# A change to a kernel

A Trainium2 kernel in raw Bass. Each change is traced through the code before it is run; then its result is given, and at the end why.

## The inputs

From the reference program:

~~~python
kernel_name = 'mk_gnn_resnorm_d4_gnn_r32_0ad430'
~~~

The reference program's inputs, by name, type and shape:

~~~text
x: float32 [3125, 128]
src: int32 [53125]
dst: int32 [53125]
edge_attr_20: float32 [53125, 20]
edge_attr_64: float32 [53125, 64]
edge_weight: float32 [53125]
L0_gnn_eps: float32 [4]
L0_gnn_W1: float32 [4, 32, 128]
L0_gnn_b1: float32 [4, 32]
L0_gnn_g1: float32 [4, 32]
L0_gnn_bt1: float32 [4, 32]
L0_gnn_W2: float32 [4, 32, 32]
L0_gnn_b2: float32 [4, 32]
L0_gnn_g2: float32 [4, 32]
L0_gnn_bt2: float32 [4, 32]
L0_gnn_W3: float32 [4, 128, 32]
L0_gnn_b3: float32 [4, 128]
L1_gnn_W1: float32 [128, 320]
L1_gnn_b1: float32 [128]
L1_gnn_W2: float32 [128, 128]
L1_gnn_b2: float32 [128]
L1_gnn_U1: float32 [128, 256]
L1_gnn_c1: float32 [128]
L1_gnn_U2: float32 [128, 128]
L1_gnn_c2: float32 [128]
L2_gnn_W1: float32 [3, 128, 256]
L2_gnn_W2: float32 [3, 256, 128]
L2_gnn_gamma: float32 [3, 256]
L2_gnn_beta: float32 [3, 256]
L2_gnn_t: float32 [3]
L3_gnn_W_in: float32 [128, 128]
L3_gnn_b_in: float32 [128]
L3_gnn_W_f: float32 [128, 20]
L3_gnn_b_f: float32 [128]
L3_gnn_W_out: float32 [128, 128]
L3_gnn_b_out: float32 [128]
~~~

## The kernel

This version passes the check below. Parts that the changes do not touch are left out, as marked.

~~~python
import numpy as np
import concourse.bass as bass
import concourse.mybir as mybir
from contextlib import ExitStack
F32, BF16, F16 = mybir.dt.float32, mybir.dt.bfloat16, mybir.dt.float16
I32, I16 = mybir.dt.int32, mybir.dt.int16
ALU = mybir.AluOpType
ACT = mybir.ActivationFunctionType
AX = mybir.AxisListType
N = 3125
E = 53125
D = 128
P = 125
# ... lines 14 to 18 left out
UH = 3
# ... lines 20 to 24 left out
PIECES = [(j, j * PW, min(PW, N - j * PW)) for j in range((N + PW - 1) // PW)]
NP = len(PIECES)
ACT_P = [0, 2, 4]
DVE_P = [1, 3, 5, 6]
GL, GH = 4, 32
# ... lines 30 to 33 left out
EPS_MSG = 1e-7
# ... lines 35 to 40 left out
NR = 4
assert NC < 256 * 256 and (NC + 2) // 3 < 256
class Steps:
    def __init__(self, eng, sem, base=0, apart=False):
        self.eng, self.sem, self.base, self.n, self.apart = eng, sem, base, 0, apart
    def __call__(self, ins):
        self.n += 1
        ins.then_inc(self.sem, 1)
        self.eng.wait_ge(self.sem, self.base + self.n)
        if self.apart:
            self.eng.nop(nofuse=True)
# ... lines 52 to 60 left out
def build(nc, a, out):
    ctx = ExitStack()
    with ctx, nc.allow_non_contiguous_dma(reason="small columns"):
        used, held = {}, []
        def sem(name):
            used[name] = used.get(name, 0) + 1
            held.append(nc.alloc_semaphore(f"{name}_{used[name]}"))
            return held[-1]
# ... lines 69 to 76 left out
        small = ctx.enter_context(nc.sbuf_tensor("small", [128, 1256], F32))
# ... lines 78 to 80 left out
        T = [work[:, k * N:(k + 1) * N] for k in range(4)]
# ... lines 82 to 106 left out
        self.nc, self.eng, self.top = nc, eng, NT * steps
# ... lines 108 to 110 left out
        return self.nc.s_assert_within(self.eng.snap(self.register, min_val=1, max_val=self.top), 1, self.top)
# ... lines 112 to 115 left out
def prepare(G, keep):
    nc, a, sem, work, ranges, ident, ps = (G[k] for k in ("nc", "a", "sem", "work", "ranges", "ident", "ps"))
# ... lines 118 to 123 left out
    table, tmp, fix, whole = w_(1, NR * NT), w_(1, NT), w_(1, NT), w_(1, NT, I32)
    first, steps_n = w_(1, NT), w_(1, NT)
# ... lines 126 to 131 left out
    before, rest = w_(P, P, BF16), w_(P, P, BF16)
    s_load, s_const, s_v = sem("indices_loaded"), sem("constants_ready"), sem("vector_step")
# ... lines 134 to 136 left out
    with nc.Block() as block:
        @block.sync
        def _(eng):
            eng.dma_start(raw_s, a["src_cols"][:, :]).then_inc(s_load, 16)
            eng.dma_start(raw_d, a["dst_cols"][:, :]).then_inc(s_load, 16)
            eng.dma_start(raw_r, a["weight_cols"][:, :]).then_inc(s_load, 16)
            eng.dma_start(rows_i, a["dst"].rearrange("(r c) -> r c", r=CR)).then_inc(s_load, 16)
# ... lines 144 to 187 left out
        def _(eng):
            step = Steps(eng, s_v)
            eng.wait_ge(s_load, 64)
# ... lines 191 to 222 left out
            eng.tensor_reduce(keys[:, NT:2 * NT], g3, axis=AX.X, op=ALU.max).then_inc(s_keys, 1)
# ... lines 224 to 233 left out
            def scan(k, h):
# ... lines 235 to 244 left out
                eng.scalar_tensor_tensor(chosen[k], hi, bin_id[:, bass.ds(h, 1)], place[k][:, 0:NC], ALU.is_equal,
                                         ALU.mult).then_inc(s_chosen, 1)
# ... lines 247 to 298 left out
def adjacency(G, keep):
    nc, a, sem, work, ranges, ident, ps, adj = (G[k] for k in
                                                ("nc", "a", "sem", "work", "ranges", "ident", "ps", "adj"))
# ... lines 302 to 308 left out
    s_ = Words(small)
# ... lines 310 to 370 left out
            def tile(w):
                if not first_of_all(w):
                    for g in range(4):
                        store(w, g)
                eng.wait_ge(s_tile, w + 1)
                for j in on_scalar:
                    _, c0, cw = PIECES[j]
                    eng.activation(counts[:, c0:c0 + cw], ps[0:P, j, 0:cw], ACT.Copy).then_inc(s_cs, 1)
# ... lines 379 to 397 left out
            def tile(w):
                start, count = load_range(nc, eng, ranges, R_ADJ, w, ASTEPS, AS)
                t = 0 if first_of_all(w) else passed.now()
                hots(w, at(start, 0), t, AS - 1)
                with eng.Fori(1, count) as i:
                    for k in range(AS):
                        hots(w, at(start, i), t + i, k)
                passed.add(count)
                if not (isinstance(w, int) and w == NT - 1):
                    begin, _ = load_range(nc, eng, ranges, R_ADJ, w + 1, ASTEPS, AS)
                    t = passed.now()
                    for k in range(AS - 1):
                        hots(w + 1, at(begin, 0), t, k)
                eng.wait_ge(s_tile, w + 1)
                for j in on_vector:
                    _, c0, cw = PIECES[j]
                    eng.tensor_copy(counts[:, c0:c0 + cw], ps[0:P, j, 0:cw]).then_inc(s_cv, 1)
# ... lines 415 to 426 left out
            def step(t, opens=None):
                for k in range(AS):
                    eng.wait_ge(s_hot[k], t + 1)
                    for j, c0, cw in PIECES:
                        if opens is not None and k == 0 and not first_of_all(opens):
                            if j in on_scalar:
                                eng.wait_ge(s_cs, (opens - 1) * len(on_scalar) + on_scalar.index(j) + 1)
                            else:
                                eng.wait_ge(s_cv, (opens - 1) * len(on_vector) + on_vector.index(j) + 1)
                        ins = eng.matmul(ps[0:P, j, 0:cw], dst_hot[k], src_hot[k][:, c0:c0 + cw],
                                         start=opens is not None and k == 0, stop=False, skip_group_check=True)
                    ins.then_inc(s_free[k], 1)
# ... lines 439 to 446 left out
            def tile(w):
                _, count = load_range(nc, eng, ranges, R_ADJ, w, ASTEPS, AS)
                before = 0 if first_of_all(w) else passed.now()
                step(before, opens=w)
                transposes(w, 0)
                step(before + 1)
                transposes(w, 1)
                with eng.Fori(2, count - 1) as i:
                    step(before + i)
                transposes(w, 2)
                step(before + count - 1)
                transposes(w, 3)
                passed.add(count)
                eng.matmul(ps[0:P, NP - 1, 0:1], zero16, zero16[:, 0:1], start=False, stop=True,
                           skip_group_check=True).then_inc(s_tile, 1)
# ... lines 462 to 468 left out
def gin(G):
    nc, a, sem, small, ident, ps, adj, T, deg_row = (
        G[k] for k in ("nc", "a", "sem", "small", "ident", "ps", "adj", "T", "deg_row"))
    s_ = Words(small)
# ... lines 473 to 478 left out
    stats, mv, sd, scale, shift, tmp = s_(GH, 6 * NP), s_(GH, 2), s_(GH, 1), s_(GH, 1), s_(GH, 1), s_(GH, 1)
# ... lines 480 to 484 left out
    X, S, zb, h = T[1], T[2], T[3][0:GH, :], T[2][0:GH, :]
    halves = [(0, 0, 16), (1, 16, NT)]
    s_load, s_merge, s_v, s_a = sem("weights_loaded"), sem("merge_ready"), sem("vector_step"), sem("scalar_step")
# ... lines 488 to 490 left out
    s_z = [sem("z1_ready"), sem("z2_ready")]
# ... lines 492 to 494 left out
    with nc.Block() as block:
        @block.sync
        def _(eng):
            for dst, src in ((T[0], a["x"]), (w1, a["gin_w1"]), (w2, a["gin_w2"]), (w3, a["gin_w3"]),
                             (b3, a["gin_b3"]),
                             (eps, a["gin_eps"].rearrange("(o l) -> o l", o=1).to_broadcast([D, GL]))):
                eng.dma_start(dst, src).then_inc(s_load, 16)
            for i, name in enumerate(("b1", "g1", "bt1", "b2", "g2", "bt2")):
                eng.dma_start(vec[:, i * GL:(i + 1) * GL], a["gin_" + name]).then_inc(s_load, 16)
        @block.vector
        def _(eng):
            once = Steps(eng, s_v)
# ... lines 507 to 511 left out
            eng.wait_ge(s_load, 192)
            once(eng.tensor_scalar(eps, eps, 1.0, None, ALU.add))
            for j in DVE_P:
                _, c0, cw = PIECES[j]
                eng.tensor_copy(X[:, c0:c0 + cw], T[0][:, c0:c0 + cw]).then_inc(s_xv, 1)
            first = once.n
            PER = 12
            with eng.Fori(0, GL) as l:
                step = Steps(eng, s_v, l * PER + first)
# ... lines 521 to 523 left out
                eng.tensor_scalar(w1e, w1[:, bass.ds(l * GH, GH)], eps[:, bass.ds(l, 1)], None, ALU.mult)
# ... lines 525 to 529 left out
                for b, s0, s1 in halves:
                    y = ps[0:P, b, 0:(s1 - s0) * GH].rearrange("p (s c) -> p s c", c=GH)
                    eng.wait_ge(s_hi, l * 2 + b + 1)
                    step(eng.tensor_tensor(rest[:, s0:s1, :], y, parts[:, s0:s1, 0:GH], ALU.subtract))
                    step(eng.tensor_copy(parts[:, s0:s1, GH:2 * GH], rest[:, s0:s1, :]))
                    eng.tensor_tensor(parts[:, s0:s1, 2 * GH:3 * GH], rest[:, s0:s1, :],
                                      parts[:, s0:s1, GH:2 * GH], ALU.subtract).then_inc(s_parts, 1)
                for i, j in enumerate(DVE_P):
                    _, c0, cw = PIECES[j]
                    eng.wait_ge(s_sum, l * NP + j + 1)
                    eng.tensor_copy(S[0:YW - 1, c0:c0 + cw], ps[0:YW - 1, j, 0:cw]).then_inc(s_sv, 1)
                for n in range(2):
                    for j, c0, cw in PIECES:
                        eng.wait_ge(s_zb[n], l * NP + j + 1)
# ... lines 544 to 549 left out
                    step(eng.tensor_tensor(scale, scale, vl[:, 3 * n + 1:3 * n + 2], ALU.mult))
                    step(eng.tensor_tensor(tmp, mv[:, 0:1], scale, ALU.mult))
                    eng.tensor_tensor(shift, vl[:, 3 * n + 2:3 * n + 3], tmp, ALU.subtract).then_inc(s_aff[n], 1)
                for j in DVE_P:
                    _, c0, cw = PIECES[j]
                    eng.wait_ge(s_x, l * NP + j + 1)
                    eng.tensor_scalar(X[:, c0:c0 + cw], ps[:, j, 0:cw], b3l, None, ALU.add).then_inc(s_xv, 1)
                assert step.n == PER, step.n
        @block.scalar
        def _(eng):
            eng.wait_ge(s_load, 192)
            for j in ACT_P:
                _, c0, cw = PIECES[j]
                eng.activation(X[:, c0:c0 + cw], T[0][:, c0:c0 + cw], ACT.Copy).then_inc(s_xa, 1)
            with eng.Fori(0, GL) as l:
# ... lines 565 to 569 left out
                for j in ACT_P:
                    _, c0, cw = PIECES[j]
                    eng.wait_ge(s_sum, l * NP + j + 1)
                    eng.activation(S[0:YW - 1, c0:c0 + cw], ps[0:YW - 1, j, 0:cw], ACT.Copy).then_inc(s_sa, 1)
                for n in range(2):
                    for j, c0, cw in PIECES:
                        eng.wait_ge(s_z[n], l * NP + j + 1)
# ... lines 577 to 584 left out
                for j in ACT_P:
                    _, c0, cw = PIECES[j]
                    eng.wait_ge(s_x, l * NP + j + 1)
                    eng.activation(X[:, c0:c0 + cw], ps[:, j, 0:cw], ACT.Identity, bias=b3l).then_inc(s_xa, 1)
        @block.tensor
        def _(eng):
            eng.wait_ge(s_merge, 1)
            with eng.Fori(0, GL) as l:
# ... lines 593 to 595 left out
                for b, s0, s1 in halves:
                    for s in range(s0, s1):
                        ins = eng.matmul(ps[0:P, b, (s - s0) * GH:(s - s0 + 1) * GH], X[:, s * P:(s + 1) * P], w1l,
# ... lines 599 to 601 left out
                def tile(s, start, last):
                    for j, c0, cw in PIECES:
                        if isinstance(s, int):
                            w, m = parts[:, s, 0:YW - 1], adj[:, s, c0:c0 + cw]
                        else:
                            w = parts[:, bass.ds(s, 1), 0:YW - 1].rearrange("p o c -> p (o c)")
                            m = adj[:, bass.ds(s, 1), c0:c0 + cw].rearrange("p o c -> p (o c)")
                        ins = eng.matmul(ps[0:YW - 1, j, 0:cw], w, m, start=start, stop=last, skip_group_check=True)
                        if last:
                            ins.then_inc(s_sum, 1)
# ... lines 612 to 615 left out
                for j, c0, cw in PIECES:
# ... lines 617 to 621 left out
                    eng.matmul(ps[0:GH, j, 0:cw], w1e, X[:, c0:c0 + cw], start=False, stop=True).then_inc(s_z[0], 1)
                for j, c0, cw in PIECES:
                    eng.wait_ge(s_h[0], l * NP + j + 1)
                    eng.nop(nofuse=True)
                    eng.matmul(ps[0:GH, j, 0:cw], w2l, h[:, c0:c0 + cw], start=True, stop=True).then_inc(s_z[1], 1)
                for j, c0, cw in PIECES:
                    eng.wait_ge(s_h[1], l * NP + j + 1)
                    eng.matmul(ps[:, j, 0:cw], w3l, h[:, c0:c0 + cw], start=True, stop=True).then_inc(s_x, 1)
def layernorm(G, save_degree=False):
    nc, sem, small, ident, ps, T, deg_row = (G[k] for k in ("nc", "sem", "small", "ident", "ps", "T", "deg_row"))
    s_ = Words(small)
    ones, epsc, inv = s_(D, D), s_(D, 1), s_(P, NT)
    groups = [(g, range(4 * g, min(NT, 4 * g + 4))) for g in range((NT + 3) // 4)]
    z, d, sq = T[1], T[2], T[3]
    s_const, s_z, s_mean, s_d, s_sq = (sem(n) for n in ("constants_ready", "residual_added", "mean_ready",
# ... lines 637 to 639 left out
    with nc.Block() as block:
# ... lines 641 to 646 left out
        def _(eng):
            eng.memset(epsc, EPS_LN)
            eng.memset(ones, 1.0 / D).then_inc(s_const, 1)
            for j, c0, cw in PIECES:
                eng.tensor_tensor(z[:, c0:c0 + cw], T[0][:, c0:c0 + cw], z[:, c0:c0 + cw], ALU.add).then_inc(s_z, 1)
            if save_degree:
                eng.wait_ge(s_deg, 16)
            for j, c0, cw in PIECES:
                eng.wait_ge(s_mean, j + 1)
                eng.tensor_tensor(d[:, c0:c0 + cw], z[:, c0:c0 + cw], ps[:, j, 0:cw], ALU.subtract).then_inc(s_d, 1)
            eng.wait_ge(s_sd, 1)
            eng.reciprocal(inv, inv).then_inc(s_inv, 1)
            for g, tiles in groups:
                c0, c1 = tiles[0] * P, (tiles[-1] + 1) * P
                eng.wait_ge(s_spread, g + 1)
                eng.tensor_tensor(T[0][:, c0:c1], d[:, c0:c1], ps[:, g, 0:c1 - c0], ALU.mult)
        @block.tensor
        def _(eng):
            eng.wait_ge(s_const, 1)
            for j, c0, cw in PIECES:
                eng.wait_ge(s_z, j + 1)
# ... lines 668 to 674 left out
            for g, tiles in groups:
                for i, s in enumerate(tiles):
# ... lines 677 to 698 left out
        before = passed.now()
# ... lines 700 to 704 left out
def edge_mlp(G):
    nc, a, sem, work, small, ranges, ident, ps, T, p_rows, deg_row, x_kept = (
        G[k] for k in ("nc", "a", "sem", "work", "small", "ranges", "ident", "ps", "T", "p_rows", "deg_row", "x_kept"))
    x, R = T[0], T[2]
    gathered = [T[0][0:P, h * UH * D:(h + 1) * UH * D] for h in range(2)]
    HALVES = range(2)
    q_rows = work[0:P, 4 * N - NT * D:4 * N].rearrange("p (s c) -> p s c", c=D)
    r_ = Words(work, N, 2 * N)
    src_i, dst_f = r_(P, NC + 1, I32), r_(P, NC + 1)
    row_ring = r_(P, US * D)
    rows = [row_ring[:, h * UH * D:(h + 1) * UH * D] for h in HALVES]
    stage = [T[2][0:P, g * 512:(g + 1) * 512] for g in range(5)] + [row_ring[:, 0:512], row_ring[:, 512:640]]
    hots = r_(P, US * P)
    hot = [hots[:, h * UH * P:(h + 1) * UH * P] for h in HALVES]
# ... lines 719 to 721 left out
    hot16 = [r_(P, UH * P, BF16) for _ in HALVES]
    q_part = [r_(P, D, BF16) for _ in range(3)]
    tile_lo, iota = r_(P, NT), r_(P, P)
    idx = [r_(P, UH, I32) for _ in HALVES]
    s_ = Words(small)
    attr = [s_(FE, UH * P) for _ in HALVES]
    zero = small[FE:FE + 1, UH * P:UH * P + D].bitcast(BF16)[:, 0:D]
    w1e = s_(FE, D)
    hot_t = [s_(P, UH * P, BF16) for _ in HALVES]
    groups = [(g, range(4 * g, min(NT, 4 * g + 4))) for g in range((NT + 3) // 4)]
    s_load, s_const, s_dst = sem("weights_loaded"), sem("constants_ready"), sem("dst_ready")
# ... lines 733 to 739 left out
    SUM, PROD = ps[:, 7, 0:P], [ps[0:P, h, 0:UH * D] for h in HALVES]
    TRANS = [ps[:, 2 + h, :].bitcast(BF16)[0:P, 0:UH * 128].rearrange("p (k e) -> p k e", e=128)[:, :, 0:P]
             for h in HALVES]
    ident16 = ident[:, :].bitcast(BF16).rearrange("p (c t) -> p c t", t=2)[0:P, 0:P, 1]
    with nc.Block() as block:
        @block.sync
        def _(eng):
            for dst, src in ((src_i[:, 0:NC], a["src_cols"]), (dst_i, a["dst_cols"]), (wa, a["mlp_w1a"]),
                             (wb, a["mlp_w1b"]),
                             (b1, a["mlp_b1"].rearrange("(o c) -> o c", o=1).to_broadcast([P, D]))):
                eng.dma_start(dst, src).then_inc(s_load, 16)
            eng.dma_start(x_kept[:, :], x).then_inc(s_kept, 16)
            p_view = p_rows.rearrange("(s p) c -> p s c", p=P)
            for g, tiles in groups:
                eng.wait_ge(s_p, g + 1)
                eng.dma_start(p_view[:, tiles[0]:tiles[-1] + 1, :],
# ... lines 756 to 758 left out
            eng.dma_start(w1e, a["mlp_w1e"]).then_inc(s_load, 16)
            def body(w, c, q, opens):
                for h in HALVES:
                    if not first_of_all(q):
                        eng.wait_ge(s_prod[h], q)
                    eng.dma_start(attr[h], a["edge_attr_64"][:, bass.ds((c + h * UH) * P, UH * P)]).then_inc(s_attr[h], 16)
            walk(nc, eng, ranges, R_DST, body, lambda q: None)
        @block.gpsimd
        def _(eng):
# ... lines 768 to 772 left out
            eng.wait_ge(s_load, 96)
            eng.wait_ge(s_prow, 16 * len(groups))
            eng.wait_ge(s_kept, 16)
            def body(w, c, q, opens):
                for h in HALVES:
# ... lines 778 to 780 left out
                    eng.tensor_copy(idx[h], src_i[:, bass.ds(c + h * UH, UH)]).then_inc(s_idx[h], 1)
                    eng.wait_ge(s_idx[h], q + 1)
                    eng.nop(nofuse=True)
                    for k in range(UH):
                        eng.indirect_dma_start(gathered[h][:, k * D:(k + 1) * D], None, p_rows[:, :],
                                               bass.IndirectOffsetOnAxis(ap=idx[h][:, k:k + 1], axis=0)
# ... lines 787 to 789 left out
        def _(eng):
            eng.wait_ge(s_load, 80)
            eng.tensor_copy(dst_f[:, 0:NC], dst_i).then_inc(s_dst, 1)
            for g, tiles in groups:
                n = len(tiles)
                eng.wait_ge(s_rows, g + 1)
                eng.tensor_tensor(q_rows[:, tiles[0]:tiles[-1] + 1, :],
# ... lines 797 to 802 left out
            def hots_of(w, c, q, h):
# ... lines 804 to 806 left out
                for k in range(UH):
                    ins = eng.tensor_scalar(hot16[h][:, k * P:(k + 1) * P], iota, tile_lo[:, bass.ds(w, 1)],
                                            dst_f[:, bass.ds(c + h * UH + k, 1)], ALU.add, ALU.is_equal)
                ins.then_inc(s_h16[h], 1)
            def add(n, h):
                eng.wait_ge(s_prod[h], n)
                eng.wait_ge(s_g[h], n * (16 * UH))
                if h == 1 or not isinstance(n, int):
                    eng.wait_ge(s_tot[h], n - 1 + h)
                eng.tensor_tensor(rows[h], PROD[h], gathered[h], ALU.add).then_inc(s_add[h], 1)
            def split(w, q):
# ... lines 818 to 822 left out
                for k in range(2):
                    eng.tensor_copy(q_part[k], rest).then_inc(s_split, 1)
                    eng.wait_ge(s_split, w * 4 + 2 * k + 1)
                    eng.tensor_tensor(rest, rest, q_part[k], ALU.subtract).then_inc(s_split, 1)
# ... lines 827 to 846 left out
        def _(eng):
            for g, tiles in groups:
                eng.wait_ge(s_rows, g + 1)
                eng.activation(stage[g], ps[0:P, g % 4, 0:len(tiles) * D], ACT.Copy).then_inc(s_p, 1)
# ... lines 851 to 859 left out
            def evacuate(w):
                eng.wait_ge(s_tile, w)
                at = nc.s_assert_within(w * P - P, 0, N - P) if not isinstance(w, int) else w * P - P
# ... lines 863 to 874 left out
        def _(eng):
            eng.wait_ge(s_load, 80)
            for g, tiles in groups:
# ... lines 878 to 880 left out
                for b, w in ((g % 4, wa), (4 + g % 4, wb)):
                    for i, s in enumerate(tiles):
# ... lines 883 to 888 left out
            eng.wait_ge(s_load, 96)
# ... lines 890 to 893 left out
            def products(q, h):
# ... lines 895 to 898 left out
                for k in range(UH):
# ... lines 900 to 904 left out
            def total(n, h):
                eng.wait_ge(s_h32[h], n)
                eng.wait_ge(s_relu[h], n)
                for k in range(UH):
# ... lines 909 to 911 left out
            def body(w, c, q, opens):
                for h in HALVES:
# ... lines 914 to 916 left out
                    for k in range(UH):
# ... lines 918 to 939 left out
    b2, c1, c2 = n_(1, D), n_(D, 1), n_(D, 1)
    deg, agg, out = T[3][0:1, :], T[1], T[1]
    s_load, s_back, s_m, s_mo = (sem(n) for n in ("weights_loaded", "x_back", "messages_ready", "messages_read_out"))
    s_u, s_uo, s_o = sem("hidden_ready"), sem("hidden_read_out"), sem("update_ready")
    with nc.Block() as block:
        @block.sync
        def _(eng):
            for dst, src in ((w2, a["mlp_w2"]), (u1a, a["mlp_u1a"]), (u1b, a["mlp_u1b"]), (u2, a["mlp_u2"]),
                             (b2, a["mlp_b2"].rearrange("(o c) -> o c", o=1)), (deg, deg_row),
                             (c1, a["mlp_c1"].rearrange("(c o) -> c o", o=1)),
                             (c2, a["mlp_c2"].rearrange("(c o) -> c o", o=1))):
                eng.dma_start(dst, src).then_inc(s_load, 16)
            eng.dma_start(x, x_kept[:, :]).then_inc(s_back, 16)
        @block.tensor
        def _(eng):
            eng.wait_ge(s_load, 128)
# ... lines 956 to 975 left out
        def _(eng):
            for j, c0, cw in PIECES:
                eng.wait_ge(s_u, j + 1)
                eng.activation(R[:, c0:c0 + cw], ps[:, j, 0:cw], ACT.Relu, bias=c1).then_inc(s_uo, 1)
def genconv(G):
    nc, a, sem, small, ranges, ident, ps, adj, T, x_kept = (
        G[k] for k in ("nc", "a", "sem", "small", "ranges", "ident", "ps", "adj", "T", "x_kept"))
# ... lines 983 to 985 left out
    s_ = Words(small)
    parts = [s_(P, 3 * D, BF16) for _ in range(2)]
    e = [s_(D, P) for _ in range(2)]
    m, rest = s_(D, P), s_(P, D)
# ... lines 990 to 999 stand in the diff
    s_z, s_e, s_m, s_f = sem("exponents_ready"), sem("exp_ready"), sem("message_ready"), sem("weighted_ready")
    s_tr, s_hi, s_rest, s_mid, s_parts = (sem(n) for n in ("transposed", "high_ready", "rest_ready", "middle_ready",
                                                           "parts_ready"))
    s_used, s_sum, s_dena, s_denv = (sem(n) for n in ("parts_used", "piece_summed", "den_by_scalar", "den_by_vector"))
    s_inv, s_num, s_agg, s_h = sem("den_step"), sem("sums_combined"), sem("aggregate_step"), sem("node_input_ready")
# ... lines 1005 to 1012 left out
    def tiles(eng, body):
        body(0, 0, True, False)
        with eng.Fori(0, 11) as i:
            body(i * 2 + 1, 1, False, False)
            body(i * 2 + 2, 0, False, False)
        body(23, 1, False, False)
        body(24, 0, False, True)
    def tile_cols(table, s):
        return table[:, s * P:(s + 1) * P] if isinstance(s, int) else table[:, bass.ds(s * P, P)]
    with nc.Block() as block:
        @block.sync
        def _(eng):
            eng.dma_start(t_all, a["agg_t"].rearrange("(o l) -> o l", o=1).to_broadcast([D, AL])).then_inc(s_t, 16)
            eng.dma_start(x_kept[:, :], T[0]).then_inc(s_saved, 16)
            with eng.Fori(0, AL) as l:
# ... lines 1028 to 1030 left out
                eng.wait_ge(s_h, (l + 1) * NP)
# ... lines 1032 to 1036 left out
        def _(eng):
            with eng.Fori(0, AL) as l:
# ... lines 1039 to 1048 left out
                with eng.Fori(0, count) as b:
                    r = before + b
                    def weighted(s, k, first, last):
# ... lines 1052 to 1054 left out
                        eng.tensor_tensor(e[k], e[k], m, ALU.mult).then_inc(s_f, 1)
                    tiles(eng, weighted)
        @block.vector
        def _(eng):
            once = Steps(eng, s_v)
            eng.memset(epsc, EPS_BN)
            once(eng.memset(before_f, 0.0))
# ... lines 1062 to 1085 stand in the diff
                step(eng.tensor_copy(shift_s, lim[:, 0:1]))
                eng.wait_ge(s_top, l + 1)
                step.apart = True
                bl = ranges[0:1, bass.ds(l * 2 + NT * R_BAND, 1)]
# ... lines 1090 to 1093 left out
                step.apart = False
                eng.wait_ge(s_band, l + 1)
                eng.nop(nofuse=True)
# ... lines 1097 to 1109 stand in the diff
                    def tile(q, s, k, last=False):
                        n = r * (2 * NT) + q * NT + s
                        eng.wait_ge(s_hi, n + 1)
                        if q == 1 and not last:
                            message(s + 1)
                        eng.tensor_tensor(rest, MISC, parts[k][:, 0:D], ALU.subtract).then_inc(s_rest, 1)
                        eng.wait_ge(s_rest, n + 1)
                        eng.tensor_copy(parts[k][:, D:2 * D], rest).then_inc(s_mid, 1)
                        eng.wait_ge(s_mid, n + 1)
                        eng.tensor_tensor(parts[k][:, 2 * D:3 * D], rest, parts[k][:, D:2 * D],
                                          ALU.subtract).then_inc(s_parts, 1)
                        eng.wait_ge(s_parts, n + 2)
                        eng.nop(nofuse=True)
                    def weights(i, c0, cw):
                        d, ac = den[:, bass.ds(c0, cw)], acc[:, bass.ds(c0, cw)]
                        ds_ = Steps(eng, s_inv, r * (4 * NT) + i * 4, apart=True)
                        ds_(eng.tensor_scalar(d, d, 1e-31, None, ALU.max))
# ... lines 1127 to 1133 stand in the diff
                        eng.tensor_copy(den[:, c0:c0 + cw], ps[:, j, 0:cw]).then_inc(s_denv, 1)
                    eng.wait_ge(s_denv, r * len(DVE_P) + len(DVE_P))
                    eng.wait_ge(s_dena, r * len(ACT_P) + len(ACT_P))
                    eng.wait_ge(s_acc, l + 1)
                    def tile_and_weights(s, k, first, last):
                        tile(1, s, k, last)
                        weights(s, s * P, P)
                    message(0)
                    tiles(eng, tile_and_weights)
                    for j, c0, cw in PIECES:
                        eng.wait_ge(s_sum, r * (2 * NP) + NP + j + 2)
                        d, ac = den[:, c0:c0 + cw], acc[:, c0:c0 + cw]
                        eng.tensor_tensor(d, ps[:, j, 0:cw], d, ALU.mult).then_inc(s_num, 1)
# ... lines 1147 to 1153 stand in the diff
                for k in range(2):
                    for j, c0, cw in PIECES:
                        eng.wait_ge(s_h1o, l * (2 * NP) + k * NP + j + 1)
# ... lines 1157 to 1163 left out
                    step(eng.tensor_tensor(sc, sc, vec[:, k:k + 1], ALU.mult))
                    step(eng.tensor_tensor(tmp, mv[:, 0:1], sc, ALU.mult))
                    eng.tensor_tensor(sh, vec[:, 2 + k:3 + k], tmp, ALU.subtract).then_inc(s_aff, 1)
                for j, c0, cw in PIECES:
                    if j in DVE_P:
                        eng.wait_ge(s_x, l * NP + j + 1)
                        eng.tensor_scalar(x[:, c0:c0 + cw], ps[:, j, 0:cw], 0.0, None, ALU.max).then_inc(s_xv, 1)
# ... lines 1171 to 1178 stand in the diff
        def _(eng):
            with eng.Fori(0, AL) as l:
                eng.wait_ge(s_band, l + 1)
                eng.nop(nofuse=True)
                count, before = bands(eng, l)
                with eng.Fori(0, count) as b:
# ... lines 1185 to 1191 stand in the diff
                        n = r * (2 * NT) + q * NT + s
                        if first:
                            eng.wait_ge(s_sum, (r * 2 + q) * NP + 1)
# ... lines 1195 to 1198 left out
                    for q in range(2):
                        exponential(q, 0, 0, True)
                        exponential(q, 1, 1, False)
                        def body(s, k, first, last):
                            high(q, s, k, first)
                            if not last and not (isinstance(s, int) and s >= 23):
                                exponential(q, s + 2, k, False)
                        tiles(eng, body)
                        if q == 0:
                            for j in ACT_P:
                                _, c0, cw = PIECES[j]
                                eng.wait_ge(s_sum, r * (2 * NP) + j + 2)
                                eng.activation(den[:, c0:c0 + cw], ps[:, j, 0:cw], ACT.Copy).then_inc(s_dena, 1)
                for k in range(2):
                    for j, c0, cw in PIECES:
                        eng.wait_ge(s_h1, l * (2 * NP) + k * NP + j + 1)
# ... lines 1215 to 1223 left out
                for j in ACT_P:
                    _, c0, cw = PIECES[j]
                    eng.wait_ge(s_x, l * NP + j + 1)
                    eng.activation(x[:, c0:c0 + cw], ps[:, j, 0:cw], ACT.Relu).then_inc(s_xa, 1)
        @block.tensor
        def _(eng):
# ... lines 1230 to 1232 left out
            with eng.Fori(0, AL) as l:
# ... lines 1234 to 1239 left out
                with eng.Fori(0, count) as b:
                    r = before + b
                    for q in range(2):
# ... lines 1243 to 1247 left out
                        def products(s, k, first, last):
                            n = r * (2 * NT) + q * NT + s
                            eng.wait_ge(s_parts, n + 2)
                            for i in range(3):
                                for j, c0, cw in PIECES:
                                    if first and i == 0:
                                        if q == 0 and j == 0:
                                            eng.wait_ge(s_num, r * NP + 1)
# ... lines 1256 to 1259 left out
                                    if isinstance(s, int):
# ... lines 1261 to 1263 left out
                                    ins = eng.matmul(ps[:, j, 0:cw], parts[k][:, i * D:(i + 1) * D], cols,
                                                     start=first and i == 0, stop=last and i == 2,
                                                     skip_group_check=True)
                                    if last and i == 2:
                                        ins.then_inc(s_sum, 1)
                            if not last:
                                ins.then_inc(s_used, 1)
                        transpose(0, 0)
                        def both(s, k, first, last):
                            if not last:
                                transpose(s + 1, 1 - k)
                            products(s, k, first, last)
                        tiles(eng, both)
                for k in range(2):
                    for j, c0, cw in PIECES:
                        if k == 0:
                            eng.wait_ge(s_h, l * NP + j + 1)
                            if j == 0:
                                eng.wait_ge(s_w1, l * 32 + 32)
                        else:
                            eng.wait_ge(s_h1o, l * (2 * NP) + j + 1)
# ... lines 1285 to 1287 left out
                for j, c0, cw in PIECES:
                    eng.wait_ge(s_r1, l * (2 * NP) + 2 * j + 2)
# ... lines 1290 to 1295 left out
def interaction(G):
    nc, a, sem, work, small, ranges, ident, ps, T, adj = (
        G[k] for k in ("nc", "a", "sem", "work", "small", "ranges", "ident", "ps", "T", "adj"))
    h_rows, edge_rows = G["h_rows"], G["edge_rows"]
    x, S = T[0], T[2]
    S_late = work[:, 2 * N - P:3 * N]
# ... lines 1302 to 1308 left out
    gathered, pre, soft, msg, hot = ([free(P, UH * n) for _ in HALVES] for n in (D, D, D, D, P))
    attr_t = [free(UH * ROW, P) for _ in HALVES]
    attr, rel, rcut = free(P, US * ROW), free(P, US), free(P, US)
    iota, tile_lo, idx = free(P, P), free(P, NT), [free(P, UH, I32) for _ in HALVES]
    b_in, zero, w_f = free(P, D), free(1, D, BF16), free(UH * ROW, UH * D)
    s_ = Words(small)
    w_in, w_out, b_out = s_(D, D), s_(D, D), s_(D, 1)
    LOADS = 5
    cuts = [i * (NC // LOADS) for i in range(LOADS + 1)]
    s_load, s_const, s_er, s_dst = sem("weights_loaded"), sem("constants_ready"), sem("edge_rows_loaded"), sem("dst_ready")
    s_rows, s_h, s_hrow, s_wz = sem("rows_ready"), sem("h_read_out"), sem("h_rows_written"), sem("weights_zeroed")
    s_st, s_rel, s_hot, s_agg = sem("attributes_staged"), sem("places_ready"), sem("hots_ready"), sem("edges_summed")
    s_idx, s_g, s_tr, s_at, s_prod, s_pre, s_min, s_exp, s_ln, s_soft, s_msg = (
        [sem(f"{n}_{h}") for h in "ab"] for n in (
            "index_ready", "rows_gathered", "transposed", "attributes_ready", "filter_product", "filter_read_out",
            "bounded", "exp_ready", "log_ready", "softplus_ready", "message_ready"))
    s_half, s_tile, s_ev = sem("half_ready"), sem("tile_summed"), sem("tile_read_out")
# ... lines 1326 to 1332 stand in the diff
        register = eng.alloc_register(f"steps_{nc.get_next_instruction_name()}")
        eng.reg_mov(register, 0)
        peeled = [b for b in (first, second) if b]
# ... lines 1336 to 1341 left out
                body(w, at(start, u), before + u)
            eng.reg_add(register, register, count)
        return eng.snap(register, min_val=1, max_val=NT * STEPS)
# ... lines 1345 to 1353 stand in the diff
                eng.dma_start(rows_t[:, c0 * ROW:c1 * ROW], er[:, c0 * ROW:c1 * ROW]).then_inc(s_er, 16)
            eng.wait_ge(s_wz, 1)
            for k in range(UH):
                cols = w_f[:, k * D:(k + 1) * D]
                eng.dma_start(cols[k * ROW:k * ROW + FR, :], a["int_w_f"]).then_inc(s_load, 16)
                eng.dma_start(cols[k * ROW + FR:k * ROW + FR + 1, :],
                              a["int_b_f"].rearrange("(o c) -> o c", o=1)).then_inc(s_load, 16)
            h_view = h_rows.rearrange("(s p) c -> p s c", p=P)
            for g, tiles in groups:
                eng.wait_ge(s_h, g + 1)
                eng.dma_start(h_view[:, tiles[0]:tiles[-1] + 1, :],
                              stage[g][:, 0:len(tiles) * D].rearrange("p (s c) -> p s c", c=D)).then_inc(s_hrow, 16)
            eng.wait_ge(s_hrow, 16 * len(groups))
        @block.gpsimd
        def _(eng):
# ... lines 1369 to 1382 left out
            for h in HALVES:
                for k in range(UH):
                    eng.indirect_dma_start(gathered[h][:, k * D:(k + 1) * D], None, G["p_rows"][:, :],
                                           bass.IndirectOffsetOnAxis(ap=idx[h][:, k:k + 1], axis=0)
# ... lines 1387 to 1389 left out
            def body(w, c, q):
                for h in HALVES:
                    eng.wait_ge(s_msg[h], q + 1)
                    eng.nop(nofuse=True)
                    eng.tensor_copy(idx[h], dst_i[:, bass.ds(c + h * UH, UH)]).then_inc(s_idx[h], 1)
                    eng.wait_ge(s_idx[h], q + 1)
                    eng.nop(nofuse=True)
                    for k in range(UH):
                        eng.indirect_dma_start(gathered[h][:, k * D:(k + 1) * D], None, h_rows[:, :],
                                               bass.IndirectOffsetOnAxis(ap=idx[h][:, k:k + 1], axis=0)
                                               ).then_inc(s_g[h], 16)
            units(eng, body)
        @block.vector
        def _(eng):
# ... lines 1404 to 1410 stand in the diff
                eng.tensor_tensor(stage[g][:, 0:n * D].rearrange("p (s c) -> p s c", c=D),
                                  ps[0:P, g % 4, 0:n * D].rearrange("p (s c) -> p s c", c=D),
                                  b_in.unsqueeze(1).to_broadcast([P, n, D]), ALU.add).then_inc(s_h, 1)
# ... lines 1414 to 1417 left out
            def hots(q):
                eng.wait_ge(s_agg, q + 1)
                for k in range(US):
                    ins = eng.tensor_scalar(hot[k // UH][:, k % UH * P:(k % UH + 1) * P], iota, rel[:, k:k + 1],
                                            rcut[:, k:k + 1], ALU.is_equal, ALU.mult)
                ins.then_inc(s_hot, 1)
            def message(q, h):
# ... lines 1425 to 1427 left out
                eng.wait_ge(s_g[h], (q + 1) * (16 * UH))
                eng.tensor_tensor(msg[h], soft[h], gathered[h], ALU.mult).then_inc(s_msg[h], 1)
            def body(w, c, q):
# ... lines 1431 to 1440 left out
                eng.tensor_scalar(rel, at3[:, :, SRC_C], tile_lo[:, bass.ds(w, 1)], None, ALU.subtract)
# ... lines 1442 to 1454 left out
        def _(eng):
# ... lines 1456 to 1459 left out
            def body(w, c, q, first=False):
# ... lines 1461 to 1470 left out
                if first:
                    evacuate(w)
            units(eng, body, lambda w, c, q: body(w, c, q, True))
# ... lines 1474 to 1480 stand in the diff
                for i, s in enumerate(tiles):
                    ins = eng.matmul(ps[0:P, g % 4, i * D:(i + 1) * D], x[:, s * P:(s + 1) * P], w_in,
                                     start=True, stop=True)
# ... lines 1484 to 1489 stand in the diff
                eng.matmul(SUM, zero, zero[:, 0:P], start=True, stop=False, skip_group_check=True)
            def closed():
                eng.matmul(SUM[:, 0:1], zero, zero[:, 0:1], start=False, stop=True,
                           skip_group_check=True).then_inc(s_tile, 1)
            def front(q):
                eng.wait_ge(s_st, q + 1)
                for h in HALVES:
                    eng.transpose(TRANS[h], attr[:, h * UH * ROW:(h + 1) * UH * ROW], ident[0:P, 0:P]).then_inc(s_tr[h], 1)
# ... lines 1498 to 1501 left out
            def totals(q):
                eng.wait_ge(s_hot, q + 1)
                for h in HALVES:
                    eng.wait_ge(s_msg[h], q + 1)
                    for k in range(UH):
                        ins = eng.matmul(SUM, msg[h][:, k * D:(k + 1) * D], hot[h][:, k * P:(k + 1) * P],
                                         start=False, stop=False, skip_group_check=True)
                ins.then_inc(s_agg, 1)
            def first(w, c, q):
# ... lines 1511 to 1523 left out
            q = units(eng, body, first, second)
# ... lines 1525 to 1528 left out
    b_low, e = s_(D, 1), T[1]
    with nc.Block() as block:
        @block.tensor
        def _(eng):
            for j, c0, cw in PIECES:
                eng.matmul(ps[:, j, 0:cw], w_out, S[:, c0:c0 + cw], start=True, stop=True).then_inc(s_o, 1)
# ... lines 1535 to 1543 left out
        def _(eng):
            eng.tensor_scalar(b_low, b_out, -LOG2, None, ALU.add).then_inc(s_b, 1)
            for j, c0, cw in PIECES:
                eng.wait_ge(s_o, j + 1)
                eng.tensor_scalar(e[:, c0:c0 + cw], ps[:, j, 0:cw], b_out, A_MAX, ALU.add, ALU.min).then_inc(s_m, 1)
# ... lines 1549 to 1554 left out
    nc, sem, T, out = G["nc"], G["sem"], G["T"], G["out"]
# ... lines 1556 to 1561 left out
def layout(inputs):
    i = {k: np.asarray(v) for k, v in inputs.items()}
    cols = lambda v: v.reshape(NC, P).T
    spare = lambda v: np.concatenate([v, np.zeros((v.shape[0], (STEPS * US - NC) * P), v.dtype)], axis=1)
    r = dict(x=i["x"].T, dst=i["dst"], src_cols=cols(i["src"]), dst_cols=cols(i["dst"]),
# ... lines 1567 to 1577 left out
    gb = np.stack([i["L2_gnn_gamma"].reshape(AL, 2, D), i["L2_gnn_beta"].reshape(AL, 2, D)], axis=1)
# ... lines 1579 to 1581 left out
    r.update(int_w_in=i["L3_gnn_W_in"].T, int_b_in=i["L3_gnn_b_in"], int_w_f=i["L3_gnn_W_f"].T,
             int_b_f=i["L3_gnn_b_f"], int_w_out=i["L3_gnn_W_out"].T, int_b_out=i["L3_gnn_b_out"])
    return {k: np.ascontiguousarray(v) for k, v in r.items()}
def kernel(**inputs):
# ... lines 1586 to 1591 left out
    out = nc.dram_tensor("out", (D, N), F32, kind="ExternalOutput").ap()
# ... lines 1593 to 1595 left out
~~~

## The check

Each version is built for the chip and then run in the instruction-level simulator with its race detector on. The run must end, and the outputs must be finite and agree with the reference within bounds. A version can fail by a data race, a semaphore race, a deadlock, NaN or inf, wrong values, a read of memory that it has not written, or a refusal by the build. The simulator fills memory that was never written with NaN and refuses most reads of bytes that still belong to an earlier tile.

## Change 1, to the kernel above

~~~diff
--- before.py
+++ after.py
@@ -990,10 +990,11 @@
     w1 = s_(D, AH)
     vec = s_(D, 4)
     t_all = s_(D, AL)
+    logits, eps_t = s_(D, 2), s_(D, 1)
     ext, lim, spread, top = s_(D, 2), s_(D, 2), s_(D, 1), s_(D, 1)
     shift_s, t_l, before_f, steps_f = s_(D, 1), s_(D, 1), s_(1, 1), s_(1, 1)
     stats, mv, sd, scale, shift, tmp, epsc = (s_(D, n) for n in (6 * NP, 2, 1, 2, 2, 1, 1))
-    extremes = s_(D, 2 * NP)
+    greatest, shift_z = s_(D, NP), s_(D, 1)
     MISC = ps[0:P, 7, 0:D]
     s_saved, s_t, s_w1, s_w2 = sem("x_saved"), sem("t_loaded"), sem("w1_loaded"), sem("w2_loaded")
     s_v, s_spread, s_top, s_band = sem("vector_step"), sem("spread_ready"), sem("spread_reduced"), sem("bands_ready")
@@ -1062,24 +1063,23 @@
             eng.tensor_copy(x, T[0]).then_inc(s_copied, 1)
             eng.wait_ge(s_copied, 1)
             for j, c0, cw in PIECES:
-                eng.tensor_reduce(extremes[:, j:j + 1], x[:, c0:c0 + cw], axis=AX.X, op=ALU.max)
-                eng.tensor_reduce(extremes[:, NP + j:NP + j + 1], x[:, c0:c0 + cw], axis=AX.X, op=ALU.min)
-            once(eng.memset(tmp, 0.0))
+                eng.tensor_reduce(greatest[:, j:j + 1], x[:, c0:c0 + cw], axis=AX.X, op=ALU.max)
+            once(eng.memset(ext[:, 1:2], 0.0))
             eng.wait_ge(s_t, 16)
             eng.wait_ge(s_saved, 16)
             first = once.n
-            PER = 19
+            PER = 20
             with eng.Fori(0, AL) as l:
                 step = Steps(eng, s_v, l * PER + first)
                 eng.wait_ge(s_xa, l * len(ACT_P) + 1)
                 eng.wait_ge(s_xv, l * len(DVE_P) + 1)
                 eng.tensor_copy(t_l, t_all[:, bass.ds(l, 1)])
-                eng.tensor_reduce(ext[:, 0:1], extremes[:, 0:NP], axis=AX.X, op=ALU.max)
-                step(eng.tensor_reduce(ext[:, 1:2], extremes[:, NP:2 * NP], axis=AX.X, op=ALU.min))
-                step(eng.tensor_scalar(ext, ext, 0.0, EPS_MSG, ALU.max, ALU.add))
-                step(eng.tensor_scalar(ext, ext, t_l, None, ALU.mult))
-                eng.tensor_reduce(lim[:, 0:1], ext, axis=AX.X, op=ALU.max)
-                step(eng.tensor_reduce(lim[:, 1:2], ext, axis=AX.X, op=ALU.min))
+                step(eng.tensor_reduce(ext[:, 0:1], greatest, axis=AX.X, op=ALU.max))
+                step(eng.tensor_scalar(logits, ext, 0.0, EPS_MSG, ALU.max, ALU.add))
+                step(eng.tensor_scalar(logits, logits, t_l, None, ALU.mult))
+                eng.tensor_reduce(lim[:, 0:1], logits, axis=AX.X, op=ALU.max)
+                step(eng.tensor_reduce(lim[:, 1:2], logits, axis=AX.X, op=ALU.min))
+                step(eng.tensor_scalar(eps_t, t_l, EPS_MSG, None, ALU.mult))
                 step(eng.tensor_tensor(spread, lim[:, 0:1], lim[:, 1:2], ALU.subtract))
                 step(eng.tensor_scalar(spread, spread, BAND - REACH, 1.0 / BAND, ALU.add, ALU.mult))
                 eng.tensor_scalar(spread, spread, 0.0, float(1 << 19), ALU.max, ALU.min).then_inc(s_spread, 1)
@@ -1097,13 +1097,13 @@
                 count, before = bands(eng, l)
                 with eng.Fori(0, count) as b:
                     r = before + b
-                    zs = Steps(eng, s_agg, r * (NP + 3))
-                    for c0, c1 in ((0, P), (P, N)):
-                        zc, xc = z[:, c0:c1], x[:, c0:c1]
-                        zs(eng.tensor_scalar(zc, xc, 0.0, EPS_MSG, ALU.max, ALU.add))
-                        eng.tensor_scalar(zc, zc, t_l, shift_s, ALU.mult, ALU.subtract).then_inc(s_z, 1)
-                        eng.wait_ge(s_z, r * 4 + (2 if c0 else 0) + 1)
-                        eng.tensor_scalar(zc, zc, 0.0, None, ALU.min).then_inc(s_z, 1)
+                    zs = Steps(eng, s_agg, r * (NP + 4))
+                    zs(eng.tensor_tensor(shift_z, eps_t, shift_s, ALU.subtract))
+                    def exponents(c0, c1):
+                        zc = z[:, c0:c1]
+                        zs(eng.tensor_scalar(zc, x[:, c0:c1], 0.0, t_l, ALU.max, ALU.mult))
+                        eng.tensor_scalar(zc, zc, shift_z, 0.0, ALU.add, ALU.min).then_inc(s_z, 1)
+                    exponents(0, P)
                     def message(s):
                         eng.wait_ge(s_f, r * NT + s + 1)
                         eng.tensor_scalar(m, tile_cols(x, s), 0.0, EPS_MSG, ALU.max, ALU.add).then_inc(s_m, 1)
@@ -1127,7 +1127,11 @@
                         ds_(eng.reciprocal(d, d))
                         ds_(eng.scalar_tensor_tensor(d, d, float(np.exp(REACH)), d, ALU.is_le, ALU.mult))
                         ds_(eng.scalar_tensor_tensor(d, ac, 0.0, d, ALU.is_equal, ALU.mult))
-                    tiles(eng, lambda s, k, first, last: tile(0, s, k))
+                    def tile_and_exponents(s, k, first, last):
+                        tile(0, s, k)
+                        if first:
+                            exponents(P, N)
+                    tiles(eng, tile_and_exponents)
                     for i, j in enumerate(DVE_P):
                         _, c0, cw = PIECES[j]
                         eng.wait_ge(s_sum, r * (2 * NP) + j + 2)
@@ -1147,7 +1151,7 @@
                         eng.wait_ge(s_num, r * NP + j + 2)
                         zs(eng.tensor_tensor(ac, ac, d, ALU.add))
                     zs(eng.tensor_scalar(shift_s, shift_s, -BAND, None, ALU.add))
-                    assert zs.n == NP + 3
+                    assert zs.n == NP + 4
                 for j, c0, cw in PIECES:
                     eng.tensor_tensor(x[:, c0:c0 + cw], x[:, c0:c0 + cw], acc[:, c0:c0 + cw], ALU.add).then_inc(s_h, 1)
                 eng.wait_ge(s_w1, l * 32 + 32)
@@ -1171,8 +1175,7 @@
                         eng.wait_ge(s_xv, l * len(DVE_P) + DVE_P.index(j) + 2)
                     else:
                         eng.wait_ge(s_xa, l * len(ACT_P) + ACT_P.index(j) + 2)
-                    eng.tensor_reduce(extremes[:, j:j + 1], x[:, c0:c0 + cw], axis=AX.X, op=ALU.max)
-                    ins = eng.tensor_reduce(extremes[:, NP + j:NP + j + 1], x[:, c0:c0 + cw], axis=AX.X, op=ALU.min)
+                    ins = eng.tensor_reduce(greatest[:, j:j + 1], x[:, c0:c0 + cw], axis=AX.X, op=ALU.max)
                 step(ins)
                 assert step.n == PER, step.n
         @block.scalar
@@ -1185,7 +1188,7 @@
                     r = before + b
                     def exponential(q, s, k, first):
                         n = r * (2 * NT) + q * NT + s
-                        eng.wait_ge(s_z, r * 4 + (2 if first else 4))
+                        eng.wait_ge(s_z, r * 2 + (1 if first else 2))
                         eng.wait_ge(s_tr, n + (2 if first else 1))
                         eng.activation(e[k], tile_cols(z, s), ACT.Exp).then_inc(s_e, 1)
                     def high(q, s, k, first):
@@ -1326,7 +1329,8 @@
     A_MAX = 40.0
     half = s_(D, 1)
     SUM, PROD, TRANS = ps[:, 7, 0:P], [ps[0:P, h, 0:UH * D] for h in HALVES], [ps[0:UH * ROW, 2 + h, 0:P] for h in HALVES]
-    WEIGHTS = 16 * (4 + 2 * UH)
+    WEIGHTS = 16 * (2 + 2 * UH)
+    s_in = sem("input_weights_loaded")
     def units(eng, body, first=None, second=None):
         def at(start, u):
             return nc.s_assert_within(start + u * US, 0, NC + 1 - US)
@@ -1345,9 +1349,10 @@
     with nc.Block() as block:
         @block.sync
         def _(eng):
-            for dst, src in ((w_in, a["int_w_in"]), (w_out, a["int_w_out"]),
-                             (b_out, a["int_b_out"].rearrange("(c o) -> c o", o=1)),
+            for dst, src in ((w_in, a["int_w_in"]),
                              (b_in, a["int_b_in"].rearrange("(o c) -> o c", o=1).to_broadcast([P, D]))):
+                eng.dma_start(dst, src).then_inc(s_in, 16)
+            for dst, src in ((w_out, a["int_w_out"]), (b_out, a["int_b_out"].rearrange("(c o) -> c o", o=1))):
                 eng.dma_start(dst, src).then_inc(s_load, 16)
             er = edge_rows.rearrange("(p c) f -> p (c f)", p=P)
             for c0, c1 in zip(cuts, cuts[1:]):
@@ -1404,7 +1409,7 @@
             eng.memset(half, 0.5).then_inc(s_half, 1)
             eng.memset(row3[:, NC:NC + 1, 0:SRC_C], 0.0)
             eng.memset(row3[:, NC:NC + 1, SRC_C:ROW], -1.0)
-            eng.wait_ge(s_load, WEIGHTS)
+            eng.wait_ge(s_in, 32)
             for g, tiles in groups:
                 n = len(tiles)
                 eng.wait_ge(s_rows, g + 1)
@@ -1474,7 +1479,7 @@
             evacuate(NT)
         @block.tensor
         def _(eng):
-            eng.wait_ge(s_load, WEIGHTS)
+            eng.wait_ge(s_in, 32)
             for g, tiles in groups:
                 if g >= 4:
                     eng.wait_ge(s_h, g - 3)
@@ -1484,6 +1489,7 @@
                 ins.then_inc(s_rows, 1)
             eng.wait_ge(s_h, len(groups))
             eng.wait_ge(s_const, 4)
+            eng.wait_ge(s_load, WEIGHTS)
             for s in [s_agg] + s_tr + s_pre + s_ln:
                 eng.nop(nofuse=True).then_inc(s, 1)
             def opened():
~~~

### Trace

1. Hunks in order.
   - Genconv allocations: adds `logits` (2), `eps_t` (1), `greatest` (NP) and `shift_z` (1), and drops `extremes` (2·NP).
   - Vector prologue: only maxima go into `greatest`. The memset moves from `tmp` to `ext[:, 1:2]`, and `PER` goes from 19 to 20.
   - Layer head: `logits` replaces the in-place `ext`, and a step for `eps_t` is added.
   - Band head: `shift_z` is computed, then `exponents(0, P)`. There is one `s_z` increment per call, and the `s_agg` base becomes `r * (NP + 4)`.
   - First pass: `exponents(P, N)` moves inside `tile_and_exponents`, after `tile(0, 0, 0)`.
   - The assert becomes `NP + 4`, and the layer tail reduces only into `greatest`.
   - Scalar: the `s_z` thresholds become `r * 2 + (1 if first else 2)`.
   - Interaction: new `s_in`, `WEIGHTS` reduced, and two early waits replaced by `s_in >= 32`. The tensor engine's `s_load` wait moves later.

2. Space. `PIECES` covers N=3125, and the bank indices run 0 to 6 (`ACT_P` plus `DVE_P`), so NP=7. Words added are 2+1+7+1=11 and words dropped are 14. The `small` buffer's use falls by 3 words per partition, so space cannot become a refusal.

3. Is `ext[:, 1:2]` written before it is read, and does it survive a layer? `once(eng.memset(ext[:, 1:2], 0.0))` waits for its own completion. In the layer only `ext[:, 0:1]` is written, and the following scalar ops write `logits`. The zero persists, so column 1 of `logits` becomes EPS_MSG·t. Since max(x,0) is at least 0, this is a valid outer bound for the message, and the spread can only grow. No wrong value arises here.

4. Layer step count. Of the printed steps, `ext` reduce, two `logits` ops, `lim` reduce, `spread` and `spread` were already there, and `eps_t` adds one. 19+1=20 matches `PER`. `eps_t` reads `t_l`, whose copy precedes a waited reduce on the same engine; the Trainium skill calls the VectorE queue strict FIFO, and two further steps are waited on before this read. That closes.

5. Algebra of the exponents. Old: min((max(x,0)+EPS)·t − shift, 0). New: max(x,0)·t, then plus `shift_z` = EPS·t − shift, then min with 0. These are equal up to rounding. The operands are `0.0, t_l` and `shift_z, 0.0`, one immediate and one [P,1] pointer each, which the skill's VectorE page allows as scalar operands. The intermediate write of `zc` goes through `zs`, which waits before the second op reads it, and `shift_z` is waited on too.

6. `s_agg` count per band: `shift_z` 1, two calls of `exponents` 2, seven `ac` additions, one `shift_s` update. The total is 11 = NP+4. `tiles` calls `body(0, 0, True, False)` once, outside its inner `Fori`, so the second `exponents` is emitted once, in a position where the `zs` count of 3 is right. The assert holds.

7. Order of the two `s_z` increments. For r=0 the vector engine issues `exponents(0, P)`, giving `s_z` = 1. It then calls `tiles(eng, tile_and_exponents)`, whose first body runs `tile(0, 0, 0)` before `if first: exponents(P, N)`. Inside that `tile`, n=0, and the first instruction is `eng.wait_ge(s_hi, n + 1)`, that is `s_hi >= 1`. `s_z` therefore reaches 2 only after `s_hi` reaches 1.
   Question: can `s_hi` reach 1 while `s_z` is 1?

8. The scalar engine for r=0, q=0 runs, in program order:
   - `exponential(q, 0, 0, True)` waits `s_z >= 1`, which is met, then writes `e[0]`.
   - `exponential(q, 1, 1, False)` waits `s_z >= r * 2 + 2`, that is 2.
   - Only then does `tiles(eng, body)` call `high(q, 0, 0, True)`.

   The second item blocks at `s_z` = 1. Columns P to 2P of `z` really are not yet written, so the wait itself is needed. `high(0)` stands behind it on the same stream.

9. Who raises `s_hi`? The body of `high` that holds the increment is left out. What is printed: the semaphore is named "high_ready", the vector engine waits for it and then computes `MISC` minus `parts[k][:, 0:D]`, so the increment marks the high part copied out of PSUM `MISC`. `high(q, s, k, first)` on the scalar engine uses the same n. It waits for `s_sum` before the first tile of a pass, as fits a writer of `parts`. GpSimd cannot read PSUM by the Trainium skill, and the tensor engine can write only PSUM, while `parts` is in SBUF. The vector engine itself is stopped at the wait. The scalar `high` is the remaining producer.

10. Could a primed `s_hi` open the cycle? Thresholds of `n + 2`, as for `s_parts` and for `s_tr` in the first exponential, point to priming. The `s_hi` threshold is `n + 1` with n=0 for the first tile, so an initial count of 1 would let vector read tile 0 before its high part exists. The printed form fits an unprimed count.

11. Could another engine supply the second `s_z`? The two increments per band are both inside the vector function `exponents`; the old code had all four on the vector engine too. GpSimd's printed work is `e[k] * m`, later in the chain. The tensor engine's transpose of tile 0 can proceed from `e[0]`, but `both` then reaches `products(0)`, waiting `s_parts >= 2`, which vector raises in that same stuck `tile`. No outside path exists.

12. The cycle: vector waits for `s_hi >= 1`, from scalar `high(0)`; scalar waits for `s_z >= 2`, from vector `exponents(P, N)`, issued after that vector wait. In the earlier form both halves came before any `tile`, so the scalar engine could pass `exponential(1)`. This occurs in the first band of the first layer, on every schedule.

13. Interaction. `s_in` receives two loads, 32 in all, matching both waits. `s_load` keeps `w_out`, `b_out` and 2·UH filter loads, matching `16 * (2 + 2 * UH)`. `w_in` and `b_in` are covered by `s_in` before the row matmuls and the bias addition. `w_f` is covered by the tensor engine's later `s_load` wait, before the walk. This part raises no fault on the printed lines.

14. Weighing. The counts, space, algebra and interaction loads close. The remaining finding is the circular wait between the vector and scalar engines, certain in genconv's first band and met before any changed value could be compared. Its one unseen link is the `s_hi` increment, which the engine roles and names fix to `high`. The forecast is a hang.

Verdict before the run: it deadlocks (chance of passing: 4 in 100).

### Result

The version deadlocked.

~~~text
DeadlockException: Deadlock detected!
simulate(): machine quiescent with 8 timeline(s) still parked — deadlock:
  Core 0: DVE waits for ACT, ACT waits for DVE.
  The program has branches, so an instruction said to be still to come may never run.
  Core 0: DVE is stuck at I-4432 (TensorTensor, kernel.py:1115): high_ready_1 (Sem113) is 0 and must be >= 1. ACT I-5109 (Activation, kernel.py:1201) would add 1, but comes 4 instructions after I-5099, where ACT is stuck; 9 more instructions would add to it.
  Core 0: ACT is stuck at I-5099 (EventSemaphore, just before kernel.py:1193): exponents_ready_1 (Sem108) is 1 and must be >= 2. DVE I-4426 (TensorScalarPtr, kernel.py:1105) adds 1 on each pass of its loop, and DVE is stuck in that loop at I-4432; 1 more instruction would add to it.
  Core 0: SP is stuck at I-7498 (FusedRegOps, just before kernel.py:1033): node_input_ready_1 (Sem124) is 0 and must be >= 7. DVE I-4872 (TensorTensor, kernel.py:1156) would add 1, but comes 193 instructions after I-4432, where DVE is stuck; 6 more instructions would add to it.
  Core 0: PE is stuck at I-5494 (EventSemaphore, just before kernel.py:1250): exp_ready_1 (Sem109) is 1 and must be >= 2. ACT I-5095 (Activation, kernel.py:1193) adds 1 on each pass of its loop, and ACT is stuck in that loop at I-5099; 9 more instructions would add to it.
  ... the rest is left out
~~~

## Trying a fix

Step 12 found this fault. The message confirms it: DVE at line 1115 needs high_ready_1 >= 1 while ACT needs exponents_ready_1 >= 2. The first range must cover both tiles whose exponentials precede `high(0)`; widening it keeps the remainder after tile 0, as the change intended.

~~~diff
--- before.py
+++ after.py
@@ -1104,5 +1104,5 @@
                         zs(eng.tensor_scalar(zc, x[:, c0:c1], 0.0, t_l, ALU.max, ALU.mult))
                         eng.tensor_scalar(zc, zc, shift_z, 0.0, ALU.add, ALU.min).then_inc(s_z, 1)
-                    exponents(0, P)
+                    exponents(0, 2 * P)
                     def message(s):
                         eng.wait_ge(s_f, r * NT + s + 1)
@@ -1131,5 +1131,5 @@
                         tile(0, s, k)
                         if first:
-                            exponents(P, N)
+                            exponents(2 * P, N)
                     tiles(eng, tile_and_exponents)
                     for i, j in enumerate(DVE_P):
@@ -1189,5 +1189,5 @@
                     def exponential(q, s, k, first):
                         n = r * (2 * NT) + q * NT + s
-                        eng.wait_ge(s_z, r * 2 + (1 if first else 2))
+                        eng.wait_ge(s_z, r * 2 + (1 if isinstance(s, int) and s < 2 else 2))
                         eng.wait_ge(s_tr, n + (2 if first else 1))
                         eng.activation(e[k], tile_cols(z, s), ACT.Exp).then_inc(s_e, 1)
~~~

Exponentials 0 and 1 now read only columns covered by the first `s_z` increment, so `high(0)` can run and release the vector engine. Exponential 2 waits for the second increment, which comes after vector tile 0 and needs nothing later from scalar. There are still two `s_z` increments and NP + 4 steps per band, and no space is added. The left-out aliasing in interaction, and rounding, are the remaining risks that the hang may have hidden. Chance of passing: 87 in 100.

The patched version passed the check.

The run confirms that two tiles' columns before `tile` release both engines; the patched version was not run on a chip. The patch cures the fault and keeps the rest of `z` behind tile 0. The exponential of tile 0 now waits for tile 1's columns too. Calling `exponents(P, N)` before `tile(0, s, k)` would also break the cycle, but takes back the deferral.

## Why change 1 failed

The rule comes from the code: a semaphore wait holds everything behind it on that engine's stream, so two engines whose unmet waits each need an increment that stands behind the other's wait never move. In the passing kernel the loop over `((0, P), (P, N))` finished before any `tile`, which protected these lines.

A chip would hang too: the debugging page of the Trainium skill lists unsatisfiable semaphore waits as a cause of hangs (not run).

The trace in hindsight. The forecast was right. Steps 7, 8 and 12 decided it. Steps 9 and 10 rested on the left-out body of `high` and on inference about priming. The result settles both: high_ready_1 is 0, and ACT's I-5109 would raise it.

Step 11 is false in "`both` then reaches `products(0)`, waiting `s_parts >= 2`": `transpose(s + 1, 1 - k)` comes first, and the message has PE stuck on exp_ready_1, at 1, needing 2. Its conclusion, that no outside path exists, holds.

Step 4 miscounts in "two further steps are waited on": between the first reduce and `eps_t` there are three, two on `logits` and one on `lim`. The order it argues for is unaffected.

To carry over. When a producer's second increment is moved behind work that waits on the consumer, list what the consumer does in program order before it feeds that work, and check that the first increment alone covers every tile it reads up to there.
